# A change to a kernel

A Trainium2 kernel in raw Bass. Each change is traced through the code before it is run; then its result is given, and at the end why.

## The inputs

From the reference program:

~~~python
kernel_name = 'mk_decoder_postln_d1_seqx_r4_4fc5f6'
~~~

The reference program's inputs, by name, type and shape:

~~~text
x: float32 [2, 512, 1024]
ctx_4096: float32 [2, 1024, 1024]
L0_attn_wq: float32 [4096, 1024]
L0_attn_wk: float32 [1024, 1024]
L0_attn_wv: float32 [1024, 1024]
L0_attn_wo: float32 [1024, 4096]
L0_xattn_x1_scale: float32 [1]
L0_xattn_x1_zp: float32 [1]
L0_xattn_x2_scale: float32 [1]
L0_xattn_x2_zp: float32 [1]
L0_ffn_w_gate: float32 [2752, 1024]
L0_ffn_w_up: float32 [2752, 1024]
L0_ffn_w_down: float32 [1024, 2752]
~~~

## The kernel

This version passes the check below. Parts that the changes do not touch are left out, as marked.

~~~python
from contextlib import ExitStack
import concourse.bass as bass
from concourse import mybir
F32 = mybir.dt.float32
F32R = mybir.dt.float32r
BF16 = mybir.dt.bfloat16
U32 = mybir.dt.uint32
U8 = mybir.dt.uint8
I32 = mybir.dt.int32
ALU = mybir.AluOpType
ACT = mybir.ActivationFunctionType
AX_X = mybir.AxisListType.X
P = 128
BATCH, SEQ, DM = 2, 512, 1024
TOK = BATCH * SEQ
TILES = TOK // P
TPB = SEQ // P
DC = DM // P
HQ, HKV, HD = 32, 8, 128
GROUP = HQ // HKV
UNITS = GROUP * BATCH
# ... lines 22 to 27 left out
HALF = 512
NH = DM // HALF
SCALE = float(HD) ** -0.5
EPS = 1e-5
# ... lines 32 to 37 stand in the diff
PA11, PS2, PA12, PS3, PS1, PA22, PS4 = range(7)
PRODUCTS = (PA11, PS2, PA12, PS3, PS1, PA22, PS4)
FIRST_ORDER = (PA11, PS1, PA12, PS2, PS3, PA22, PS4)
OPENS = (PA11, PS2, PS1, PA22)
QUADS = (HQ + 2 * HKV) // 2
KH = DC // 2
# ... lines 44 to 48 left out
EARLY_GU, EARLY_D = 2, 8
# ... lines 50 to 56 stand in the diff
    if not isinstance(count, int) or count > 0:
        engine.wait_ge(semaphore, count)
def build(nc, x_rows, x_cols, w_att, ctx_rows, x1_scale, x1_zp, x2_scale, x2_zp, w_gu, w_down, out):
    with ExitStack() as stack:
# ... lines 61 to 63 left out
        def place(name, shape, dtype, offset=None):
            size = 4 if dtype in (F32, F32R, U32) else 2 if dtype == BF16 else 1
# ... lines 66 to 87 left out
        general = place("general", [P, 1], I32)
# ... lines 89 to 191 left out
        y_sign = place("y_sign", [P, NH, HALF], F32, fast(84))
# ... lines 193 to 271 left out
        ctx_loaded = [sem("ctx_loaded0"), sem("ctx_loaded1")]
        ctx_scaled = sem("ctx_scaled")
        ctx_rounded = sem("ctx_rounded")
        ctx_quant = sem("ctx_quant")
# ... lines 276 to 294 left out
        x2_copied = sem("x2_copied")
# ... lines 296 to 367 left out
        k_rows = nc.dram_tensor("k_rows", (HKV, BATCH, P, SEQ), F32).ap()
        v_rows = nc.dram_tensor("v_rows", (HKV, BATCH, P, SEQ), F32).ap()
        q_rows = nc.dram_tensor("q_rows", (HKV, GROUP, BATCH, P, SEQ), F32).ap()
        wo_high = nc.dram_tensor("wo_high", (HKV + 1, GROUP, P, DM), F32).ap()
        wo_low = nc.dram_tensor("wo_low", (HKV + 1, GROUP, P, DM), F32).ap()
# ... lines 373 to 375 left out
            return ap[:, c, :]
# ... lines 377 to 384 stand in the diff
        BLOCKS = (PA11, PA12, PS3, PS2, PS1, PA22, PS4)
# ... lines 386 to 519 left out
        def g_operand(k):
            if k in (G1, G2):
                rows = slice(int(k == G2) * KH, (int(k == G2) + 1) * KH)
# ... lines 523 to 546 left out
        def _(sp):
# ... lines 548 to 588 left out
            def load_out(g, half):
                cols = slice(half * HALF, (half + 1) * HALF)
# ... lines 591 to 633 left out
            def slot(g, j, first, last):
                if not (last and j + 2 >= UNITS):
                    load_query(g, j + 2)
                if first and j < 6:
                    for event in SLOT_PRODUCTS[j]:
                        keep(*late_product(event))
                if j % GROUP == 0 and not (last and j):
                    load_key(g, j // GROUP + 1)
                if j % GROUP == 1 and not (last and j > GROUP):
                    load_value(g, j // GROUP + 1)
                if j == 4:
                    load_out(g, 0)
                if j == 6:
                    load_out(g, 1)
                if first and j in (4, 5):
                    sp.wait_ge(prod_done, last_product((PS1, PA22)[j - 4]))
                    for tile in range((j - 4) * TPB, (j - 3) * TPB):
                        sp.dma_start(resid[:, tile, :], x_rows[tile]).then_inc(x_loaded[j - 4], 16)
# ... lines 652 to 659 stand in the diff
                tiles_slot(g, j, first, last)
# ... lines 661 to 799 left out
        def _(pe):
# ... lines 801 to 907 left out
            def turn_values(g, b):
                pe.wait_ge(v_loaded, g * BATCH * 16 + (b * 16 + 16))
                wait(pe, p_low, g * UNITS + b * GROUP)
                for a in range(TPB):
                    last = pe.transpose(turn_ps[:, a * P:(a + 1) * P], v_raw[:, a * P:(a + 1) * P], ident[:, :])
                last.then_inc(vt_done, 1)
            def out_product(m, into, t, half):
                b, rows = t // TPB, slice(t % TPB * P, (t % TPB + 1) * P)
# ... lines 916 to 938 left out
            def out_tile(t):
                if t == TPB:
                    pe.wait_ge(o_low, HKV * UNITS)
                for half in range(NH):
                    m = OUT_BLOCKS - 2 * (TILES - t) + half
                    pe.wait_ge(y_added, m - 1)
                    out_product(m, y_ps[1 + half], t, half)
# ... lines 946 to 951 stand in the diff
                else:
# ... lines 953 to 957 left out
                if not first or j >= 1:
# ... lines 959 to 966 stand in the diff
                pe.wait_ge(merged, HKV * UNITS)
# ... lines 968 to 974 left out
            def turn_quantised(t):
                pe.wait_ge(x_quant, t + 1)
                if t == 0:
                    pe.wait_ge(p_low, HKV * UNITS)
# ... lines 979 to 982 left out
            def cross(t):
                pe.wait_ge(xq_ready, t + 1)
                if t == 0:
                    pe.wait_ge(o_low, HKV * UNITS)
# ... lines 987 to 1001 left out
            def turn_x2(t, general):
                pe.wait_ge(ln_done[1], t + 1)
                wait(pe, x2_copied, t if general else min(t, TPB))
                if not general:
                    wait(pe, x2_taken, t - TPB)
                if t == 0:
                    pe.wait_ge(sum_ready, BATCH)
                for c in range(DC):
                    last = pe.transpose(bank(2 + c // 4)[:, (c % 4) * P:(c % 4 + 1) * P],
# ... lines 1011 to 1020 stand in the diff
                    cross(i - 3)
# ... lines 1022 to 1041 left out
            with pe.Fori(1, HKV - 1) as g:
                for j in range(UNITS):
                    slot_of(g, j, False, False)
            g = HKV - 1
            for j in range(UNITS):
                slot_of(g, j, False, True)
            out_tile(2)
            turn_probs(g, 7)
            sum_context(0, 0)
# ... lines 1051 to 1062 stand in the diff
                for c in range(KH):
                    pe.matmul(dst, w[:, c * P:(c + 1) * P], chunk(xh, c), start=(start and c == 0), stop=False, skip_group_check=True)
# ... lines 1065 to 1074 left out
            def chunk_products(n, parity, loads, order):
                first = isinstance(n, int) and n == G_FIRST
                for k, m, p in order:
                    if k == G1:
                        pe.wait_ge(gq_loaded[p], loads)
# ... lines 1080 to 1122 left out
            def gate_up(pair, m):
# ... lines 1124 to 1127 left out
                rows = slice(b * SEQ, (b + 1) * SEQ)
# ... lines 1129 to 1138 left out
            def down(part, c, slot, start, stop):
                pe.wait_ge(d_low, c + (part * FC + 1))
                pe.wait_ge(inter_ready, c + (part * FC + 1))
                for t in range(TPB):
                    rows = xt_h[:, slot, t * P:(t + 1) * P]
                    for half in range(NH):
# ... lines 1145 to 1149 left out
                        cols = slice(half * HALF, (half + 1) * HALF)
                        pe.matmul(bank(t * NH + half), rows, w_h[:, slot, cols], start=start, stop=False)
                        last = pe.matmul(bank(t * NH + half), rows, w_l[:, slot, cols], start=False, stop=stop)
                    if stop:
                        last.then_inc(down_done, 1)
                if not stop:
# ... lines 1156 to 1178 stand in the diff
                left_rest(4, gq[1][:, 0, :], 3)
# ... lines 1180 to 1205 left out
                with pe.Fori(1, TILES // 2) as r:
# ... lines 1207 to 1213 stand in the diff
                pe.wait_ge(shift_ready, TILES)
# ... lines 1215 to 1231 left out
        def _(act):
# ... lines 1233 to 1277 left out
            def value_high(g, b):
                act.wait_ge(vt_done, g * BATCH + (b + 1))
                wait(act, pv_done, g * UNITS + (b - 1) * GROUP)
                act.activation(v_h[b][:, :, :], qt(turn_ps), ACT.Copy).then_inc(v_high, 1)
# ... lines 1282 to 1309 left out
            def sums_high_pair(g, j):
                n = g * UNITS + j
                par, b, h = unit(j)
                if h == 0:
                    act.wait_ge(wo_done, g * 16 + (j // GROUP - 1) * 8)
# ... lines 1315 to 1336 left out
            def scale_context(k, odd, loads):
                act.wait_ge(ctx_loaded[odd], loads * 16)
                act.activation(ctx_raw[:, :], ctx_raw[:, :], ACT.Relu,
                               bias=param(Z2), scale=param(R2)).then_inc(ctx_scaled, 1)
            def quantise_context(k, odd):
                act.wait_ge(ctx_rounded, k + 1)
                act.activation(ctx_q[:, k if isinstance(k, int) else bass.ds(k, 1), :], ctx_raw[:, :], ACT.Identity,
                               bias=param(UNROUND)).then_inc(ctx_quant, 1)
            def slot_of(g, j, first, last):
                events = SLOT_PRODUCTS[j] if first and j < 6 else ()
                def late(event):
# ... lines 1348 to 1353 stand in the diff
                    quantise_context(k, odd)
# ... lines 1355 to 1368 left out
                if j % GROUP == 2 and not (last and j > GROUP):
# ... lines 1370 to 1377 stand in the diff
                if not first:
# ... lines 1379 to 1462 left out
            def copy_turned(t):
                act.wait_ge(xq_turned, t + 1)
                wait(act, cross_done, t - 1)
                act.activation(x_qt[:, t % 2], bank(4).bitcast(BF16).rearrange("p (c q) -> p c q", c=DC),
                               ACT.Copy).then_inc(xq_ready, 1)
# ... lines 1468 to 1471 left out
            def columns_high(t):
                act.wait_ge(x2_turned, t + 1)
                if t == 0:
                    act.wait_ge(ctx_quant, BATCH * KC)
                act.activation(xt_h[:, :, t * P:(t + 1) * P], ps[:, 2:4, :].rearrange("p a (c q) -> p (a c) q", q=P),
                               ACT.Copy)
            def columns_whole(t):
                wait(act, x2_low, t)
                act.activation(x2_whole[:, :, :], ps[:, 2:4, :].rearrange("p a (c q) -> p (a c) q", q=P),
                               ACT.Copy).then_inc(x2_copied, 1)
            def left_high(t):
                act.wait_ge(x2_turned, t + 1)
                if t == 0:
                    act.wait_ge(ctx_quant, BATCH * KC)
                act.activation(xb_h[:, :, t * P:(t + 1) * P], ps[:, 2:4, :].rearrange("p a (c q) -> p (a c) q", q=P),
                               ACT.Copy)
            def left_whole(t):
                act.activation(xb_raw[:, :, t * P:(t + 1) * P], ps[:, 2:4, :].rearrange("p a (c q) -> p (a c) q", q=P),
                               ACT.Copy).then_inc(x2_copied, 1)
            def right_high(t):
                act.wait_ge(x2_turned, t + 1)
                cols = slice((t - TPB) * P, (t - TPB + 1) * P)
                act.activation(x22_h[:, :, cols], bank(3).rearrange("p (c q) -> p c q", q=P), ACT.Copy).then_inc(x22_high, 1)
            def mixed_high(t, of, to, n, made):
                cols = slice((t - TPB) * P, (t - TPB + 1) * P)
                act.wait_ge(t_made, (t - TPB) * 4 + made)
                act.activation(t_h[:, to * KH:(to + n) * KH, cols], t_f[:, of * KH:(of + n) * KH, cols], ACT.Copy).then_inc(t_high, 1)
            def keep_early(k, source):
                act.wait_ge(half_done, k + 1)
                if k == 0:
                    act.wait_ge(x_quant, TILES)
# ... lines 1503 to 1529 stand in the diff
                        root(0, i)
                    normed(1, i - 4)
                    return
                if i < TILES + 4:
# ... lines 1534 to 1540 stand in the diff
                mixed_high(t, T3L, T3H, 2, 4)
            def slot(i):
                if 4 <= i < TILES + 4:
# ... lines 1544 to 1568 stand in the diff
                act.activation(u_act[:, e, :], source, ACT.Silu, scale=param(SIZE_G128)).then_inc(u_silu, 1)
# ... lines 1570 to 1584 left out
            def early_units():
# ... lines 1586 to 1597 left out
                unit_store(C1_LEFT, 1, 1, 0)
# ... lines 1599 to 1608 stand in the diff
                act.wait_ge(g_done, g_at(n, G1))
                wait(act, u3_made, g_count(n) - 1)
                act.activation(c_p1[:, :], g_bank(parity, G1), ACT.Copy).then_inc(p1_kept, 1)
# ... lines 1612 to 1617 left out
            def chunk_units(n, parity):
                unit_size(left(n - 1), 1)
                keep_p1(n, parity)
# ... lines 1621 to 1678 left out
            def down_high(part, c, i, slot, fresh):
# ... lines 1680 to 1689 left out
                act.activation(w_h[:, slot, :], w_raw[:, i, :], ACT.Copy).then_inc(d_high, 1)
                if part == 0 and fresh:
                    act.wait_ge(inter_done, 2 * FC)
                act.activation(xt_h[:, slot, 0:SEQ], inter_g[:, c, part * SEQ:(part + 1) * SEQ], ACT.Identity,
# ... lines 1694 to 1699 left out
            def general_root(n):
                act.wait_ge(g_var, n + 1)
# ... lines 1702 to 1708 stand in the diff
                left_silu(G_FIRST, 0)
# ... lines 1710 to 1716 left out
                for t in range(TILES):
# ... lines 1718 to 1723 left out
                    if t > 0:
# ... lines 1725 to 1731 stand in the diff
                    for i in range(2):
# ... lines 1733 to 1757 left out
        def _(pool):
# ... lines 1759 to 1847 left out
            with pool.Fori(1, HKV - 1) as g:
                for j in range(UNITS):
                    slot_of(g, j, False, False)
            for j in range(UNITS):
                slot_of(HKV - 1, j, False, True)
            def quantise_rows(t):
                pool.wait_ge(x_rounded, t + 1)
                wait(pool, xq_turned, t - 1)
                pool.tensor_scalar(x_q[:, t % 2, :], x_scaled[:, t % 2, :], 1.0, -(ROUND + CENTRE), ALU.mult,
                                   ALU.add).then_inc(x_quant, 1)
            def mixed_low(t, of, to, n, high, made):
                cols = slice((t - TPB) * P, (t - TPB + 1) * P)
                pool.wait_ge(t_high, (t - TPB) * 3 + high)
                pool.wait_ge(t_made, (t - TPB) * 4 + made)
# ... lines 1862 to 1881 stand in the diff
                    t = i - 2
                    pool.wait_ge(x_scaled_done, t + 1)
                    pool.wait_ge(sum_ready, t // TPB + 1)
                    pool.tensor_tensor(resid[:, t, :], resid[:, t, :], ctx_sum[:, t // TPB, :], ALU.add).then_inc(x1_columns, 1)
                if 3 <= i < TILES + 3:
                    t = i - 3
                    pool.wait_ge(shift_ready, t + 1)
                    pool.wait_ge(x1_columns, t + 1)
                    pool.tensor_scalar(resid[:, t, :], resid[:, t, :], 1.0, shift[:, t % 2, :], ALU.mult,
                                       ALU.add).then_inc(x1_moved, 1)
            mask_probs(HKV - 1, 7)
            for i in range(2, FIRST_SLOT + 1):
                quantise_rows(i - 2)
                slot(i, False)
            def rest_of_slots(end, general):
                for i in range(FIRST_SLOT + 1, end):
                    if i < TILES + 2:
                        quantise_rows(i - 2)
                    slot(i, general)
# ... lines 1901 to 1904 left out
            def third_sum(n, parity, loads):
                pool.wait_ge(gq_loaded[parity], loads)
                if not isinstance(n, int) or n > G_FIRST + 1:
                    pool.wait_ge(g_done, g_at(n - 2, G7))
                pool.tensor_tensor(sum_of(parity, S3_SLOT), weight_quarter(parity, 0, 0), weight_quarter(parity, 1, 0),
                                   ALU.subtract).then_inc(ws_made, 1)
            def second_sum(n, parity):
# ... lines 1912 to 1914 left out
                pool.tensor_tensor(sum_of(parity, S2_SLOT), weight_quarter(parity, 1, 1), plain(sum_of(parity, S3_SLOT)),
                                   ALU.subtract).then_inc(ws_made, 1)
            def first_sum(n, parity):
                if not isinstance(n, int) or n > G_FIRST:
                    pool.wait_ge(g_done, g_at(n - 1, G5))
                pool.tensor_tensor(sum_of(parity, S1_SLOT), weight_quarter(parity, 1, 0), weight_quarter(parity, 1, 1),
                                   ALU.add).then_inc(ws_made, 1)
            def fourth_sum(n, parity):
# ... lines 1923 to 1925 left out
                pool.tensor_tensor(sum_of(parity, S4_SLOT), weight_quarter(parity, 0, 1), plain(sum_of(parity, S2_SLOT)),
                                   ALU.subtract).then_inc(ws_made, 1)
            def sums_between(n, parity, loads):
# ... lines 1929 to 1931 left out
                if loads is not None:
                    pool.wait_ge(u_signed, left(n - 1) + 1)
                    third_sum(n + 1, 1 - parity, loads)
                    pool.wait_ge(u_product, right(n - 1) + 1)
                    second_sum(n + 1, 1 - parity)
            def gate_up_low(slot, i, f):
                pool.wait_ge(f_high, f + 1)
                pool.tensor_tensor(w_l[:, slot, :], w_raw[:, i, :], w_h[:, slot, :].bitcast(F32),
                                   ALU.subtract).then_inc(f_low, 1)
            def down_low(part, c, i, slot):
                pool.wait_ge(d_high, c + (part * FC + 1))
                pool.tensor_tensor(w_l[:, slot, :], w_raw[:, i, :], w_h[:, slot, :].bitcast(F32),
# ... lines 1944 to 1950 stand in the diff
                second_sum(2, 0)
# ... lines 1952 to 1956 left out
                with pool.Fori(2, G_LAST // 2) as r:
                    for odd in range(2):
# ... lines 1959 to 1965 stand in the diff
                        gate_up_low(f, f % 2, pair * 4 + f)
# ... lines 1967 to 1976 left out
        def _(dve):
            def x_sums(i, c):
                if i == PS1:
                    dve.tensor_tensor(chunk(xf_l[PS1], c), x_raw(X12, c), x_raw(X11, c), ALU.subtract).then_inc(x_sum, 1)
                    return
                if i == PS3:
                    dve.wait_ge(x_low, x_count(X12, c))
                    dve.tensor_tensor(x_raw(X12, c), x_raw(X22, c), x_raw(X12, c), ALU.subtract).then_inc(x_sum, 1)
                if i == PS2:
                    dve.wait_ge(x_sum, KH + 3 * c + 1)
                    dve.tensor_tensor(chunk(xf_l[PS2], c), chunk(xf_l[PS3], c), x_raw(X11, c), ALU.add).then_inc(x_sum, 1)
                if i == PA22:
                    dve.wait_ge(x_sum, KH + 3 * c + 2)
                    dve.tensor_tensor(chunk(xf_l[PA22], c), x_raw(X21, c), chunk(xf_l[PS2], c), ALU.subtract).then_inc(x_sum, 1)
            def x_rest(block, c):
                h, l = x_operand(block)
                dve.wait_ge(x_high, x_count(block, c))
                dve.tensor_tensor(chunk(l, c), x_raw(block, c), plain(chunk(h, c)), ALU.subtract).then_inc(x_low, 1)
            def x_sum_rest(i, c):
                dve.wait_ge(x_high, operand_count(i, c))
                dve.tensor_tensor(chunk(xo_l[i], c), chunk(xf_l[i], c), plain(chunk(xo_h[i], c)), ALU.subtract).then_inc(x_low, 1)
# ... lines 1998 to 2055 left out
            def value_low(g, b):
                dve.wait_ge(v_high, g * BATCH + (b + 1))
                dve.tensor_tensor(v_l[b][:, :, :], qt(turn_ps), plain(v_h[b][:, :, :]), ALU.subtract).then_inc(v_low, 1)
# ... lines 2059 to 2085 left out
            def sums_low_pair(g, j):
                n = g * UNITS + j
                par, b, h = unit(j)
                for i in range(2):
                    rows = slice(i * 2 * P, (i + 1) * 2 * P)
# ... lines 2091 to 2093 left out
            def add_product(m, source, t, half):
                cols = slice(half * HALF, (half + 1) * HALF)
# ... lines 2096 to 2104 left out
            def add_half(t, half):
                add_product(OUT_BLOCKS - 2 * (TILES - t) + half, y_ps[1 + half], t, half)
            def find_sizes():
                dve.memset(misfits[:, :], 0.0).then_inc(size_step, 1)
                dve.wait_ge(sample_loaded, 48)
                dve.scalar_tensor_tensor(out=sample[:, :, :], in0=sample[:, :, :], scalar=-1.0, in1=sample[:, :, :],
                                         op0=ALU.mult, op1=ALU.max).then_inc(size_step, 1)
# ... lines 2112 to 2116 left out
                dve.tensor_scalar(param(SIZE_D128), param(SIZE_D), 128.0, None, ALU.mult).then_inc(sizes_ready, 1)
            def add_misfits(n, s):
                dve.wait_ge(fu_checked, n + 1)
                wait(dve, fu_added, n)
                dve.tensor_tensor(misfits[:, 0:1], misfits[:, 0:1], misfits[:, 1 + s % 2:2 + s % 2], ALU.add).then_inc(fu_added, 1)
            def check_tile(g, s):
# ... lines 2123 to 2128 left out
                dve.scalar_tensor_tensor(out=raw, in0=unit, scalar=param(SIZE_G + size_of(s)), in1=raw, op0=ALU.mult,
                                         op1=ALU.not_equal, accum_out=misfits[:, 1 + s % 2:2 + s % 2]).then_inc(fu_checked, 1)
            def round_context(k, odd):
                dve.wait_ge(ctx_scaled, k + 1)
                dve.tensor_scalar(ctx_raw[:, :], ctx_raw[:, :], QMAX, ROUND, ALU.min,
                                  ALU.add).then_inc(ctx_rounded, 1)
            def slot_of(g, j, first, last):
                events = SLOT_PRODUCTS[j] if first and j < 6 else ()
                def late(event):
# ... lines 2138 to 2143 stand in the diff
                    add_slot(g, j, 0, last)
# ... lines 2145 to 2153 left out
                if not first or j >= 1:
# ... lines 2155 to 2162 stand in the diff
                    round_context(k, odd)
# ... lines 2164 to 2250 left out
            def ln_half(k, t, half):
                if 0 <= t < TILES:
                    if half == 0:
                        wait(dve, ln_done[k], t - 1)
                    cols = slice(half * HALF, (half + 1) * HALF)
# ... lines 2256 to 2282 left out
            def round_rows(t):
                dve.wait_ge(x_scaled_done, t + 1)
                dve.tensor_scalar(x_scaled[:, t % 2, :], x_scaled[:, t % 2, :], QMAX, ROUND, ALU.min,
                                  ALU.add).then_inc(x_rounded, 1)
            def cross_add(t):
                dve.wait_ge(cross_done, t + 1)
                dve.wait_ge(x1_moved, t + 1)
                dve.scalar_tensor_tensor(out=resid[:, t, :], in0=ps[:, 0:2, :].rearrange("p a n -> p (a n)"),
                                         scalar=param(S12), in1=resid[:, t, :], op0=ALU.mult,
                                         op1=ALU.add).then_inc(cross_added, 1)
                dve.wait_ge(cross_added, t + 1)
            def choose_path():
                dve.wait_ge(misfit_sum, 1)
                dve.tensor_scalar(general[:, :], bank(0)[:, 0:1], 1.0, None, ALU.min).then_inc(path_chosen, 1)
            def columns_low(t):
                dve.wait_ge(x2_copied, t + 1)
                rows = slice(t * P, (t + 1) * P)
                dve.tensor_tensor(xt_l[:, :, rows], x2_whole[:, :, :], xt_h[:, :, rows].bitcast(F32),
                                  ALU.subtract).then_inc(x2_low, 1)
            def mix_columns(t):
                s = t - TPB
                cols = slice(s * P, (s + 1) * P)
                raw1, raw2 = xb_raw[:, 0:KH, cols], xb_raw[:, KH:DC, cols]
                mixed = [t_part(t_f, k)[:, :, cols] for k in (T1L, T2L, T3L, T4L)]
                x12, x22 = (bank(k).rearrange("p (c q) -> p c q", q=P) for k in (2, 3))
                dve.wait_ge(x2_turned, t + 1)
                dve.wait_ge(x2_low, s + 1)
                dve.tensor_tensor(mixed[0], x12, raw1, ALU.subtract).then_inc(t_made, 1)
                dve.wait_ge(t_made, s * 4 + 1)
                dve.wait_ge(x22_high, s + 1)
                dve.tensor_tensor(mixed[1], x22, mixed[0], ALU.subtract).then_inc(t_made, 1)
                dve.wait_ge(t_made, s * 4 + 2)
                dve.tensor_tensor(mixed[2], mixed[1], raw1, ALU.subtract).then_inc(t_made, 1)
                dve.tensor_tensor(mixed[3], raw2, mixed[1], ALU.subtract).then_inc(t_made, 1)
                dve.tensor_tensor(x22_l[:, :, cols], x22, plain(x22_h[:, :, cols]), ALU.subtract).then_inc(x2_taken, 1)
                if t == TILES - 1:
                    dve.wait_ge(t_high, TPB * 3)
# ... lines 2320 to 2326 stand in the diff
                ln_link(0, i - 1, 0)
                ln_half(1, i - 4, 0)
                ln_link(0, i - 1, 1)
# ... lines 2330 to 2341 stand in the diff
                if i < TILES:
                    dve.wait_ge(y_added, TILE_ADDED[i])
                ln_half(0, i, 0)
                ln_link(1, i - 4, 1)
                ln_half(0, i, 1)
                ln_link(1, i - 4, 2)
                ln_variance(0, i)
                ln_link(1, i - 4, 3)
# ... lines 2350 to 2372 stand in the diff
            def rounded_up(dst, rounded, sizes):
                return dve.scalar_tensor_tensor(out=dst, in0=rounded, scalar=ROUND, in1=sizes, op0=ALU.subtract, op1=ALU.is_gt)
            def integer_part(dst, rounded, up):
                return dve.scalar_tensor_tensor(out=dst, in0=rounded, scalar=ROUND, in1=up, op0=ALU.subtract, op1=ALU.subtract)
            def with_sign(dst, sizes, signed):
                return dve.scalar_tensor_tensor(out=dst.bitcast(U32), in0=signed.bitcast(U32), scalar=0x80000000,
                                                in1=sizes.bitcast(U32), op0=ALU.bitwise_and, op1=ALU.bitwise_or)
            def unit_product(u, e, up):
                dve.wait_ge(u_silu, u + 1)
                dve.scalar_tensor_tensor(out=u_val[:, e, :], in0=up, scalar=param(SIZE_U), in1=u_act[:, e, :],
                                         op0=ALU.mult, op1=ALU.mult).then_inc(u_product, 1)
            def joined_product(u, e, source):
                dve.wait_ge(u_silu, u + 1)
                dve.wait_ge(u_signed, u - 1)
                dve.scalar_tensor_tensor(out=u_val[P - REST:P, e, :], in0=source[REST:P, :],
                                         scalar=param(SIZE_U)[REST:P, :], in1=u_act[P - REST:P, e, :],
                                         op0=ALU.mult, op1=ALU.mult).then_inc(u_product, 1)
            def unit_truncate(u, e):
                sizes = u_size[:, e, :]
                def then(k, instruction):
                    instruction.then_inc(u_step, 1)
                    dve.wait_ge(u_step, u * U_STEPS + k)
                dve.wait_ge(u_sized, u + 1)
                halves = sizes.bitcast(U32)
                then(1, dve.tensor_scalar(sizes, sizes, 0.25, HALVES - 0.25, ALU.max, ALU.add))
                then(2, dve.tensor_scalar(halves, halves, 1, 1, ALU.logical_shift_right, ALU.logical_shift_left))
                dve.scalar_tensor_tensor(out=sizes, in0=sizes, scalar=HALVES, in1=u_act[:, e, :], op0=ALU.subtract,
                                         op1=ALU.mult).then_inc(u_signed, 1)
            def early_add(k, source):
                whole = {0: 6, 1: 7, 2: 8, 3: 9, 4: 10}[k]
                dst = early[:, k, :] if k < 4 else c_j[:, :]
                dve.wait_ge(whole_done, whole)
                dve.wait_ge(early_kept, k + 1)
                dve.tensor_tensor(dst, bank(source), dst, ALU.add).then_inc(early_added, 1)
            def early_units():
# ... lines 2408 to 2421 left out
                unit_product(C0_RIGHT, 1, early[:, 1, :])
# ... lines 2423 to 2428 stand in the diff
                dve.wait_ge(g_done, g_at(n, G6))
                dve.wait_ge(p1_kept, g_count(n))
                wait(dve, u_silu, right(n) - 3)
                dve.tensor_tensor(c_u2[:, parity, :], g_bank(parity, G6), c_p1[:, :], ALU.add).then_inc(u2_made, 1)
            def third_sum2(n, parity):
                dve.wait_ge(g_done, g_at(n, G7))
                dve.tensor_tensor(c_u3[:, :], g_bank(parity, G7), c_p1[:, :], ALU.add).then_inc(u3_made, 1)
            def right_up(n, parity, dst):
                dve.wait_ge(g_done, g_at(n, G5))
                dve.wait_ge(u3_made, g_count(n))
                dve.tensor_tensor(dst[:, :], g_bank(parity, G5), c_u3[:, :], ALU.add).then_inc(up_right, 1)
            def left_up(n, parity, dst):
                dve.wait_ge(g_done, g_at(n, G4))
                dve.wait_ge(u3_made, g_count(n))
                dve.tensor_tensor(dst[:, :], g_bank(parity, G4), c_u3[:, :], ALU.add).then_inc(up_left, 1)
            def right_gate(n, parity):
                dve.wait_ge(g_done, g_at(n, G3))
                dve.wait_ge(u2_made, g_count(n))
                dve.tensor_tensor(c_u2[:, parity, :], g_bank(parity, G3), c_u2[:, parity, :], ALU.add).then_inc(gate_right, 1)
            def chunk_units(n, parity):
# ... lines 2449 to 2451 left out
                second_sum2(n, parity)
# ... lines 2453 to 2459 left out
            def last_units():
                n = G_LAST
# ... lines 2462 to 2469 stand in the diff
                unit_product(UNIT_20_LEFT, 0, c_p1[:, :])
# ... lines 2471 to 2484 left out
            def unit_finish(t, half):
                n = t * NH + half
                cols = slice(half * HALF, (half + 1) * HALF)
                sizes, rounded, whole = y_size[:, half, :], y_round[:, half, :], y_int[:, half, :]
                def then(k, instruction):
                    instruction.then_inc(y_step, 1)
                    if half == 0:
# ... lines 2492 to 2501 stand in the diff
                if half == 0:
# ... lines 2503 to 2505 left out
            def truncate(pair, m):
                n = pair * 4 + m
                dve.wait_ge(silu_done, n + 1)
                dve.tensor_tensor(act_v[:, m % 2, :], silu[:, m % 2, :], bank(2 * m + 1), ALU.mult).then_inc(v_done, 1)
                dve.wait_ge(v_done, n + 1)
                def then(k, instruction):
                    instruction.then_inc(trunc_step, 1)
                    dve.wait_ge(trunc_step, n * TRUNC_STEPS + k)
                then(1, size(act_a[:, :], act_v[:, m % 2, :]))
# ... lines 2515 to 2526 left out
            def finish(n, t):
                def then(k, instruction):
                    instruction.then_inc(trunc_step, 1)
                    dve.wait_ge(trunc_step, 2 * FC * TRUNC_STEPS + n * (DN_STEPS + G_STEPS) + k)
# ... lines 2531 to 2548 left out
                dve.tensor_scalar(var, small[:, 13:14], EPS, None, ALU.add).then_inc(g_var, 1)
                dve.wait_ge(g_root, n + 1)
                after(3, dve.reciprocal(r0, root))
                after(4, dve.scalar_tensor_tensor(out=sq, in0=r0, scalar=r0, in1=var, op0=ALU.mult, op1=ALU.mult))
                after(5, dve.tensor_scalar(corr, sq, -0.5, 1.5, ALU.mult, ALU.add))
                after(6, dve.tensor_tensor(inv, r0, corr, ALU.mult))
# ... lines 2555 to 2564 stand in the diff
                chunk_units(3, 1)
# ... lines 2566 to 2578 left out
                dve.wait_ge(ln_scale[2], TILES)
# ... lines 2580 to 2586 stand in the diff
                with dve.Fori(1, FC // 2) as pair:
# ... lines 2588 to 2631 left out
~~~

## The check

Each version is built for the chip and then run in the instruction-level simulator with its race detector on. The run must end, and the outputs must be finite and agree with the reference within bounds. A version can fail by a data race, a semaphore race, a deadlock, NaN or inf, wrong values, a read of memory that it has not written, or a refusal by the build. The simulator fills memory that was never written with NaN and refuses most reads of bytes that still belong to an earlier tile. The race detector takes semaphore waits and drains, with what follows from them, as order. Queue order serves between TensorE's matmuls and transposes, except in the row-tile case below; on another engine it does not order a compute instruction's write after an earlier compute instruction's read, whatever the distance. It also counts as data races, when nothing orders them, two engines on one PSUM bank and 32-partition quadrant, reads included; two matmuls from different row tiles of one tiling mode into one bank and quadrant; and two Pool instructions in which different Q7 cores both read or both write the same 16 partitions, the cores being counted from each operand's start partition. A wait on an engine's compute instruction covers its earlier compute instructions. Most reads of SBUF or PSUM bytes last written under another tensor's name are refused, padding included.

## Change 1, to the kernel above

~~~diff
--- before.py
+++ after.py
@@ -32,6 +32,7 @@
 MASKED = -3.0e38
 ROUND = 12582912.0
 HALVES = 4194304.0
+WIDE_HALVES = 6291456.0
 QMAX = 255.0
 LOW_BY_POOL = 6
 CENTRE = 128.0
@@ -50,7 +51,7 @@
 EARLY = EARLY_GU + EARLY_D
 U_TILES = 3 * FC
 D_NEAR = 6
-FIRST_SLOT = 5
+FIRST_SLOT = 6
 G1, G2, G3, G4, G5, G6, G7 = range(7)
 G_FIRST, G_LAST = 2, FC - 2
 def wait(engine, semaphore, count):
@@ -377,8 +378,8 @@
         def contexts(g, j, first, last):
             if not first and not last and j in (1, 3):
                 return [(g * 2 + (j // 2 - 2), j // 2, g)]
-            if last and 1 <= j <= 4:
-                k = 2 * (HKV - 2) + j - 1
+            if last and j > 0 and j % 2 == 1:
+                k = 2 * (HKV - 2) + j // 2
                 return [(k, k % 2, k // 2 + 1)]
             return []
         X11, X12, X21, X22 = range(4)
@@ -652,8 +653,8 @@
                 if first and j == 7:
                     for i, source in ((S1, x1_scale), (Z1, x1_zp), (S2, x2_scale), (Z2, x2_zp)):
                         sp.dma_start(param(i), source.rearrange("(a b) -> a b", a=1).to_broadcast([P, 1])).then_inc(prm_loaded, 16)
-                if last and j in (0, 2, 3, 4):
-                    k = 2 * (HKV - 2) + max(j - 1, 0)
+                if last and j % 2 == 0:
+                    k = 2 * (HKV - 2) + j // 2
                     load_context(k, k % 2)
                 if not first and not last and j in (0, 2):
                     load_context(g * 2 + (j // 2 - 2), j // 2)
@@ -946,6 +947,8 @@
             def slot_of(g, j, first, last):
                 early = first and j < 6
                 scores(g, j)
+                if j % GROUP == 1:
+                    turn_values(g, j // GROUP)
                 if early:
                     for event in SLOT_PRODUCTS[j]:
                         product(*late_product(event))
@@ -959,8 +962,6 @@
                     turn_probs(g, j - 1)
                 if not early:
                     out_slot(g, j, 1, last)
-                if j % GROUP == 0:
-                    turn_values(g, j // GROUP)
             def sum_context(b, half):
                 pe.wait_ge(ctx_quant, (b + 1) * KC)
                 pe.wait_ge(cur_copied, HKV * UNITS)
@@ -1011,10 +1012,10 @@
                                         resid[:, t, c * P:(c + 1) * P], ident[:, :])
                 last.then_inc(x2_turned, 1)
             def slot(i, general=False):
-                if i + 2 < TILES:
-                    out_tile(i + 2)
-                if 5 <= i < TILES + 5:
-                    turn_x2(i - 5, general)
+                if 3 <= i < TILES - 1:
+                    out_tile(i + 1)
+                if 6 <= i < TILES + 6:
+                    turn_x2(i - 6, general)
                 if 2 <= i < TILES + 2:
                     turn_quantised(i - 2)
                 if 3 <= i < TILES + 3:
@@ -1051,12 +1052,13 @@
             sum_context(0, 1)
             out_tile(3)
             values_pair(g, 6)
+            slot(2)
             sum_context(1, 0)
             sum_context(1, 1)
             pe.wait_ge(misfit_row, 1)
             pe.wait_ge(y_added, OUT_BLOCKS - 12)
             pe.matmul(bank(0)[:, 0:1], ones_bf[:, :], misfit[:, :], start=True, stop=True).then_inc(misfit_sum, 1)
-            for i in range(2, FIRST_SLOT):
+            for i in range(3, FIRST_SLOT):
                 slot(i)
             def half_product(dst, w, operand, start):
                 xh, xl = operand
@@ -1156,23 +1158,23 @@
                     last.then_inc(d_used, 1)
             path = choose(pe)
             with pe.If(path == 0):
-                for i in range(FIRST_SLOT, TILES + 2):
+                for i in range(FIRST_SLOT, TILES + 3):
                     slot(i)
                 pe.wait_ge(y_added, OUT_BLOCKS)
                 pe.wait_ge(x2_low, TPB)
                 pe.wait_ge(gq_loaded[0], 32)
                 first_half(6, gq[0][:, 0, :])
                 first_half(7, gq[0][:, 1, :])
-                slot(TILES + 2)
+                slot(TILES + 3)
                 left_rest(6, gq[0][:, 0, :], 1)
                 left_rest(7, gq[0][:, 1, :], 2)
-                slot(TILES + 3)
+                slot(TILES + 4)
                 pe.wait_ge(xq_ready, TILES)
                 pe.wait_ge(shift_ready, TILES)
                 pe.wait_ge(gq_loaded[1], 32)
                 first_half(4, gq[1][:, 0, :])
                 first_half(5, gq[1][:, 1, :])
-                slot(TILES + 4)
+                slot(TILES + 5)
                 pe.wait_ge(cross_added, TILES)
                 pe.wait_ge(jw_loaded, 16)
                 first_half(0, jw)
@@ -1207,7 +1209,7 @@
                     for k in range(2):
                         down_tile(r * 2 + k, k, False)
             with pe.Else():
-                for i in range(FIRST_SLOT, TILES + 5):
+                for i in range(FIRST_SLOT, TILES + 6):
                     slot(i, True)
                 pe.wait_ge(y_added, OUT_BLOCKS)
                 pe.wait_ge(xq_ready, TILES)
@@ -1348,6 +1350,8 @@
                     n, i = late_product(event)
                     behind(n, i, n + 1, (n + 1) // 2, (n + 1) % 2, n + 1 < QUADS)
                 copy_current(g, j)
+                if j % GROUP == 1:
+                    value_high(g, j // GROUP)
                 if not (last and j == UNITS - 1):
                     query_high(g, j + 1)
                 for k, odd, loads in contexts(g, j - 1, first, last):
@@ -1370,8 +1374,6 @@
                     if first and j == 2:
                         act.wait_ge(w_low, block_count(QUADS - 2, PS4))
                     key_high(g, j // GROUP + 1)
-                if j % GROUP == 0:
-                    value_high(g, j // GROUP)
                 for k, odd, loads in contexts(g, j, first, last):
                     act.wait_ge(prm_ready, 1)
                     scale_context(k, odd, loads)
@@ -1503,27 +1505,33 @@
                 dst = early[:, k, :] if k < 4 else c_j[:, :]
                 act.activation(dst, bank(source), ACT.Copy).then_inc(early_kept, 1)
             def fast_slot(i):
-                t = i - 5
+                t = i - 6
+                without_out = i >= TILES - 1
+                if i == TILES + 3:
+                    keep_early(0, 6)
+                    keep_early(1, 7)
+                if i == TILES + 5:
+                    keep_early(2, 4)
+                    keep_early(3, 5)
+                if without_out:
+                    if t < TPB:
+                        left_high(t)
+                    else:
+                        right_high(t)
+                    if i < TILES + 2:
+                        copy_turned(i - 2)
                 if i < TILES + 4:
                     root(1, i - 4)
                 if i < TILES + 1:
                     normed(0, i - 1)
-                if t < TPB:
+                if not without_out:
                     left_high(t)
-                else:
-                    right_high(t)
                 if i < TILES + 3:
                     row_shift(i - 3)
                 if i < TILES + 1:
                     scale_rows(i - 1)
-                if i < TILES + 2:
+                if not without_out:
                     copy_turned(i - 2)
-                if i == TILES + 2:
-                    keep_early(0, 6)
-                    keep_early(1, 7)
-                if i == TILES + 4:
-                    keep_early(2, 4)
-                    keep_early(3, 5)
                 if t < TPB:
                     left_whole(t)
                     if i < TILES:
@@ -1534,7 +1542,7 @@
                     normed(1, i - 4)
                 mixed_high(t, T1L, T1H, 1, 1)
                 mixed_high(t, T2L, T2H, 1, 2)
-                if i == TILES + 4:
+                if i == TILES + 5:
                     act.wait_ge(xq_turned, TILES)
                     keep_early(4, 0)
                     act.activation(ln[:, 0, 21:22], ln[:, 0, 20:21], ACT.Silu)
@@ -1544,25 +1552,28 @@
                     root(1, i - 4)
                 if 1 <= i < TILES + 1:
                     normed(0, i - 1)
-                if 5 <= i < TILES + 5:
-                    columns_high(i - 5)
+                if 6 <= i < TILES + 6:
+                    columns_high(i - 6)
                 if 3 <= i < TILES + 3:
                     row_shift(i - 3)
                 if 1 <= i < TILES + 1:
                     scale_rows(i - 1)
                 if 2 <= i < TILES + 2:
                     copy_turned(i - 2)
-                if 5 <= i < TILES + 5:
-                    columns_whole(i - 5)
+                if 6 <= i < TILES + 6:
+                    columns_whole(i - 6)
                 if i < TILES:
                     root(0, i)
                 if 4 <= i < TILES + 4:
                     normed(1, i - 4)
             g = HKV - 1
+            for k, odd, loads in contexts(g, UNITS - 1, False, True):
+                quantise_context(k, odd)
+            slot(0)
             probs_high(g, 7)
-            slot(0)
+            slot(1)
             sums_high_pair(g, 6)
-            for i in range(1, FIRST_SLOT):
+            for i in range(2, FIRST_SLOT):
                 slot(i)
             def unit_silu(u, e, source):
                 wait(act, u_signed, u - 1)
@@ -1599,10 +1610,10 @@
                 act.wait_ge(early_added, 1)
                 unit_silu(C0_RIGHT, 1, early[:, 0, :])
                 unit_size(C0_RIGHT, 1)
+                keep_p1(G_FIRST, 0)
                 unit_store(J_LEFT, 0, FC - 1, 0)
                 act.wait_ge(early_added, 3)
                 unit_silu(C1_RIGHT, 0, early[:, 2, :])
-                keep_p1(G_FIRST, 0)
                 unit_size(C1_RIGHT, 0)
                 unit_store(C0_RIGHT, 1, 0, 1)
             def keep_p1(n, parity):
@@ -1702,7 +1713,7 @@
                 act.activation(ln[:, 0, 15:16], ln[:, 0, 14:15], ACT.Sqrt).then_inc(g_root, 1)
             path = choose(act)
             with act.If(path == 0):
-                for i in range(FIRST_SLOT, TILES + 5):
+                for i in range(FIRST_SLOT, TILES + 6):
                     fast_slot(i)
                 early_units()
                 unit_store(C1_RIGHT, 0, 1, 1)
@@ -1725,7 +1736,7 @@
                         normed(2, t - 1)
                 root(2, TILES - 1)
             with act.Else():
-                for i in range(FIRST_SLOT, TILES + 5):
+                for i in range(FIRST_SLOT, TILES + 6):
                     slot(i)
                 act.wait_ge(wo_done, OUT_BLOCKS)
                 for c in range(2):
@@ -1862,20 +1873,20 @@
                 pool.tensor_tensor(t_l[:, of * KH:(of + n) * KH, cols], t_f[:, of * KH:(of + n) * KH, cols],
                                    plain(t_h[:, to * KH:(to + n) * KH, cols]), ALU.subtract).then_inc(t_low, 1)
             def slot(i, general):
-                if not general and 6 <= i < TPB + 6:
-                    cols = slice((i - 6) * P, (i - 5) * P)
-                    pool.wait_ge(x2_copied, i - 5)
+                if not general and 7 <= i < TPB + 7:
+                    cols = slice((i - 7) * P, (i - 6) * P)
+                    pool.wait_ge(x2_copied, i - 6)
                     pool.tensor_tensor(xb_l[:, :, cols], xb_raw[:, :, cols], plain(xb_h[:, :, cols]),
                                        ALU.subtract).then_inc(x2_low, 1)
-                if not general and TPB + 6 <= i < TILES + 6:
-                    t = i - 6
+                if not general and TPB + 7 <= i < TILES + 7:
+                    t = i - 7
                     mixed_low(t, T1L, T1H, 1, 1, 2)
                     mixed_low(t, T2L, T2H, 1, 2, 4)
                     if t < TILES - 1:
                         mixed_low(t, T3L, T3H, 2, 3, 4)
-                if general and 6 <= i < LOW_BY_POOL + 6:
-                    rows = slice((i - 6) * P, (i - 5) * P)
-                    pool.wait_ge(x2_copied, i - 5)
+                if general and 7 <= i < LOW_BY_POOL + 7:
+                    rows = slice((i - 7) * P, (i - 6) * P)
+                    pool.wait_ge(x2_copied, i - 6)
                     pool.tensor_tensor(xt_l[:, :, rows], x2_whole[:, :, :], xt_h[:, :, rows].bitcast(F32),
                                        ALU.subtract).then_inc(x2_low, 1)
                 if 2 <= i < TILES + 2:
@@ -1944,7 +1955,7 @@
                                    ALU.subtract).then_inc(d_low, 1)
             path = choose(pool)
             with pool.If(path == 0):
-                rest_of_slots(TILES + 6, False)
+                rest_of_slots(TILES + 7, False)
                 pool.wait_ge(x2_kept, 16 * TILES)
                 pool.wait_ge(x2_turned, TILES)
                 third_sum(2, 0, 64)
@@ -1959,7 +1970,7 @@
                         sums_between(r * 2 + odd, odd, r * 32 + (32 + 32 * odd))
                 sums_between(G_LAST, 0, None)
             with pool.Else():
-                rest_of_slots(max(LOW_BY_POOL + 6, TILES + 3), True)
+                rest_of_slots(max(LOW_BY_POOL + 7, TILES + 3), True)
                 pool.wait_ge(cross_done, TILES)
                 with pool.Fori(0, PAIRS) as pair:
                     for f in range(4):
@@ -2138,6 +2149,8 @@
                     n, i = late_product(event)
                     behind(n, i, n + 1, (n + 1) // 2, (n + 1) % 2, n + 1 < QUADS)
                 softmax_bias(g, j)
+                if j % GROUP == 1:
+                    value_low(g, j // GROUP)
                 for event in events[:1]:
                     late(event)
                 if not events:
@@ -2155,8 +2168,6 @@
                     probs_low(g, j - 1)
                 if not events:
                     add_slot(g, j, 1, last)
-                if j % GROUP == 0:
-                    value_low(g, j // GROUP)
                 if not first and j == UNITS - 1:
                     check_tile(g, EARLY + j)
                 for k, odd, loads in contexts(g, j, first, last):
@@ -2320,7 +2331,7 @@
                     dve.tensor_tensor(t_l[:, T3L * KH:(T3L + 2) * KH, cols], t_f[:, T3L * KH:(T3L + 2) * KH, cols],
                                       plain(t_h[:, T3H * KH:(T3H + 2) * KH, cols]), ALU.subtract).then_inc(x2_taken, 1)
             def slot(i, general=False):
-                if i == 2:
+                if i == 3:
                     choose_path()
                 if 4 <= i < TILES + 4:
                     cross_add(i - 4)
@@ -2330,12 +2341,12 @@
                 ln_half(1, i - 4, 1)
                 ln_link(0, i - 1, 2)
                 ln_variance(1, i - 4)
-                if i == 2:
+                if i == 3:
                     context_sums(1)
                 ln_link(0, i - 1, 3)
                 for half in range(NH):
-                    if 2 <= i < TILES - 2:
-                        add_half(i + 2, half)
+                    if 3 <= i < TILES - 1:
+                        add_half(i + 1, half)
                     if half == 0:
                         ln_link(0, i - 1, 4)
                 ln_link(1, i - 4, 0)
@@ -2350,23 +2361,24 @@
                 ln_link(1, i - 4, 4)
                 if 1 <= i < TILES + 1:
                     round_rows(i - 1)
-                if general and LOW_BY_POOL + 5 <= i < TILES + 5:
-                    columns_low(i - 5)
-                if not general and TPB + 5 <= i < TILES + 5:
-                    mix_columns(i - 5)
+                if general and LOW_BY_POOL + 6 <= i < TILES + 6:
+                    columns_low(i - 6)
+                if not general and TPB + 6 <= i < TILES + 6:
+                    mix_columns(i - 6)
             dve.wait_ge(fu_checked, U_TILES)
             dve.wait_ge(fu_added, U_TILES - 1)
             dve.tensor_reduce(misfit[:, :], misfits[:, :], AX_X, ALU.max).then_inc(misfit_row, 1)
             g = HKV - 1
+            slot(0)
             for half in range(NH):
                 add_half(2, half)
             probs_low(g, 7)
+            slot(1)
             context_sums(0)
-            slot(0)
             for half in range(NH):
                 add_half(3, half)
             sums_low_pair(g, 6)
-            for i in range(1, FIRST_SLOT):
+            for i in range(2, FIRST_SLOT):
                 slot(i)
             def size(dst, value):
                 return dve.scalar_tensor_tensor(out=dst, in0=value, scalar=-1.0, in1=value, op0=ALU.mult, op1=ALU.max)
@@ -2423,6 +2435,7 @@
                 early_add(2, 2)
                 early_add(3, 3)
                 unit_truncate(C0_RIGHT, 1)
+                second_sum2(G_FIRST, 0)
                 dve.wait_ge(early_added, 4)
                 unit_product(C1_RIGHT, 0, early[:, 3, :])
             def second_sum2(n, parity):
@@ -2462,8 +2475,8 @@
                 left_up(n - 1, 1, c_u3)
                 dve.wait_ge(up_left, g_count(n) - 1)
                 unit_product(left(n - 1), 1, c_u3[:, :])
+                second_sum2(n, 0)
                 unit_truncate(left(n - 1), 1)
-                second_sum2(n, 0)
                 third_sum2(n, 0)
                 left_up(n, 0, c_p1)
                 dve.wait_ge(up_left, g_count(n))
@@ -2492,10 +2505,12 @@
                         ln_link(2, t - 1, k - 1)
                     dve.wait_ge(y_step, n * Y_STEPS + k)
                 dve.wait_ge(y_read, n + 1)
-                then(1, dve.tensor_scalar(rounded, sizes, 128.0, ROUND, ALU.min, ALU.add))
-                then(2, rounded_up(whole, rounded, sizes))
-                then(3, integer_part(whole, rounded, whole))
-                then(4, dve.tensor_tensor(whole, whole, y_sign[:, half, :], ALU.mult))
+                halves = rounded.bitcast(U32)
+                then(1, dve.tensor_scalar(rounded, sizes, 128.0, -0.25, ALU.min, ALU.add))
+                then(2, dve.tensor_scalar(rounded, rounded, WIDE_HALVES, None, ALU.add))
+                then(3, dve.tensor_scalar(halves, halves, 1, 1, ALU.logical_shift_right, ALU.logical_shift_left))
+                then(4, dve.scalar_tensor_tensor(out=whole, in0=rounded, scalar=WIDE_HALVES, in1=y_sign[:, half, :],
+                                                 op0=ALU.subtract, op1=ALU.mult))
                 dve.wait_ge(x2_back[t // TPB], 16 * TPB)
                 dve.scalar_tensor_tensor(out=rows2[:, t, cols], in0=whole, scalar=127.0, in1=rows2[:, t, cols],
                                          op0=ALU.min, op1=ALU.add).then_inc(y_added2, 1)
@@ -2555,10 +2570,9 @@
                 dve.tensor_scalar(x, x, mean, inv, ALU.subtract, ALU.mult).then_inc(rows_done, 1)
             path = choose(dve)
             with dve.If(path == 0):
-                for i in range(FIRST_SLOT, TILES + 5):
+                for i in range(FIRST_SLOT, TILES + 6):
                     slot(i)
                 early_units()
-                second_sum2(G_FIRST, 0)
                 unit_truncate(C1_RIGHT, 0)
                 third_sum2(G_FIRST, 0)
                 right_up(G_FIRST, 0, c_low)
@@ -2580,7 +2594,7 @@
                 dve.tensor_scalar(rows2[:, t, :], rows2[:, t, :], ln_of(2, t)[:, 19:20], ln_of(2, t)[:, 20:21], ALU.mult,
                                   ALU.add).then_inc(ln_done[2], 1)
             with dve.Else():
-                for i in range(FIRST_SLOT, TILES + 5):
+                for i in range(FIRST_SLOT, TILES + 6):
                     slot(i, True)
                 for m in range(4):
                     truncate(0, m)
~~~

### Trace

1. Hunks in order.
 - New constant `WIDE_HALVES`. `FIRST_SLOT` goes from 5 to 6.
 - `contexts` and the SP load: in the last group, contexts 12..15 load at j=0,2,4,6 and are scaled at j=1,3,5,7 (`ctx_raw`, `ctx_loaded`).
 - `turn_values`, `value_high` and `value_low` move from the end of slots j=0,4 to the start of j=1,5 (`turn_ps`, `vt_done`, `v_high`, `v_low`).
 - PE `slot`: `out_tile(i + 1)` for i=3..6, `turn_x2(i - 6)`. PE `slot(2)` comes before `sum_context(1, ..)`, and the path ends shift by one.
 - ACT: `fast_slot` is reordered, `slot` shifted, one extra `quantise_context` added, slots 0 and 1 moved earlier, `keep_p1` earlier.
 - Pool: low halves of x2 one slot later.
 - DVE: `choose_path` and `context_sums(1)` at slot 3, `add_half(i + 1)`, slots 0 and 1 earlier, `second_sum2` earlier.
 - `unit_finish`: new truncation on `y_round`, `y_int`, `y_sign`.

2. Contexts. Middle groups 1..6 give k = 2g-2 and 2g-1, so 0..11. The last group at j=1 gives k = 12+0, odd 0, loads 7; at j=7 k=15, odd 1, loads 8. Even contexts loaded before number 6, so the seventh load is k=12, as waited. ACT quantises `contexts(g, j - 1, ..)`, which leaves k=15 for after slot 7. The new loop `contexts(g, UNITS - 1, False, True)` performs it, and `round_context(15)` stands in DVE slot 7. `sum_context(1)` waits for 16 and gets 16.

3. Can SP block on the single `ctx_raw`? At j=2 it would wait at most for context 12, quantised in ACT slot 2. ACT slot 2 prepares query 3, loaded in SP slot 1. At j=6 context 14 is quantised in ACT slot 6 and query 7 was requested in SP slot 5. No cycle.

4. Values. `turn_values(g, 0)` waits `p_low` g*8, and the last turned probabilities are unit 7 of the previous group, turned in slot 0. At slot 5 the wait is g*8+4, and `turn_probs(g, 3)` ran in slot 4. The next `turn_probs(g, 0)` still follows the value turn on PE. ACT places `value_high` after `copy_current(g, j)`; DVE places `value_low` after `softmax_bias`. PE has issued `scores(g, j)` before the turn. SP's `load_value(g, 1)` at j=1 follows `load_query(g, 3)`, so the later value turn starves no query.
 `value_high` b=0 waits `pv_done` g*8-4, past the earlier group's users of `v_h[0]`; b=1 waits g*8. These counts remain right.

5. Tail start. ACT `slot(0)` runs `root(0,0)` and needs DVE `slot(0)`, now before `add_half(2)`. DVE `slot(0)` needs only tile 0, added earlier. ACT then does `probs_high(g,7)`, DVE `add_half(2)` and `probs_low(g,7)`. PE `out_tile(2)` and `turn_probs(g,7)` depend on neither slot 1. In slot 1 ACT does `normed(0,0)`, `scale_rows(0)`, `root(0,1)`; DVE does the links and `round_rows(0)`. Each awaits an earlier step of the other.
 PE `slot(2)` only turns quantised tile 0: `x_quant` 1 comes from Pool `quantise_rows(0)`, which needs `x_rounded` 1 from DVE `slot(1)`. DVE `slot(1)` does not need PE `slot(2)`. No deadlock.

6. Output tiles. PE slots 3..6 give tiles 4..7; DVE `3 <= i < TILES - 1` adds tiles 4..7. DVE slot 4 begins `ln_half(0, 4)`, awaiting tile 4, added in slot 3. Slot 7 takes tile 7, added in slot 6. The chain keeps one slot of distance.

7. Bank 0. The misfit matmul writes `bank(0)[:, 0:1]`; `choose_path` reads it, now at DVE slot 3. `cross(0)` at PE slot 3 writes banks 0 and 1. Is the read still before that write? Formerly PE slot 3 had `out_tile(5)`, whose second half waits `y_added` >= OUT_BLOCKS-6, covering tile 4's additions in DVE slot 2, behind `choose_path`. Now PE slot 3 has `out_tile(4)`, m = OUT_BLOCKS-8 and -7, waiting at most OUT_BLOCKS-8, which is tile 3, added before DVE slot 2. `turn_quantised(1)` waits `x_quant` 2, derived from `round_rows(1)` in DVE slot 2. `xq_ready` 1 comes from ACT slot 2. None covers DVE slot 3.
 The old implicit order is therefore gone. An explicit wait could stand in `cross`: its lines 987 to 1001 are left out. The `t == 0` branch has an explicit `o_low` wait although `out_tile(4)` already implies it, so `cross` states its bank conditions itself. This stays the main open point.

8. Context sums. `sum_context(1)` follows PE slot 2, and DVE `context_sums(1)` in slot 3 is ahead of the additions of tile 4. `turn_x2(0)` waits `sum_ready` 2 at slot 6. Pool asks for `sum_ready` 2 first at t=4, slot 6. The old `turn_quantised(0)` had no visible `sum_ready` wait, and its visible result is bank 4.

9. x2 shift. `turn_x2(t)` is in slot t+6 on PE, ACT `left_high`, `right_high` and `columns_high` in t+6, DVE mixing in t+6, Pool `xb_l` in t+7. Ends are TILES+6 for ACT and DVE and, on the fast path, TILES+7 for Pool. PE's fast path covers 6..10, then 11, 12, 13; the last turns tile 7. `turn_x2(5)` in slot 11 awaits `x2_taken` 1 from DVE slot 10.
 In `fast_slot(7)`, `left_high(1)` waits PE slot 7, which awaits `ln_done[1]` 2. `normed(1, 1)` was in ACT slot 5. Moving `left_high` ahead of `root(1, 3)` makes no cycle.

10. `keep_early`. At ACT slot 11 it awaits `first_half(6)` and `first_half(7)`, issued before PE slot 11. Those need `x2_low` 4, from Pool slot 10, needing ACT slot 9. At slot 13 it awaits `first_half(4)` and `first_half(5)`, which need `xq_ready` 8 (ACT slot 9) and `shift_ready` 8 (ACT slot 10). Both are earlier.

11. Early units. `keep_p1(G_FIRST, 0)` waits `u3_made` 0 and G1. DVE issues `early_add(2)` and `early_add(3)` before `second_sum2`, so ACT's `early_added` 3 is not held up. `second_sum2` is removed from after `early_units()`, leaving one per chunk. In `last_units` it precedes a truncation with the same `u_silu` bound.

12. Truncation. WIDE_HALVES is 1.5*2^22, where the spacing is 0.5. For size 0, W-0.25 ties to even W. For n, n-0.25 ties to n. For n+0.5, the tie goes to n. For just under n+1, the sum rounds to n+0.5, and shifting right and left clears that bit to n. At 128 the result is 128, later capped by 127. The integer shift immediates match `unit_truncate`; the Trainium skill's raw-bit section (DVE scalar operands page) says shifts are exact on the lane.
 Four steps remain, each closed by `dve.wait_ge(y_step, ..)`, so in-place updates of `y_round` are ordered. Step 4 is the first write of `whole`, and it reads `y_sign`.

13. Weighing. All counts, ends and arithmetic close. The riskiest access is `cross(0)` into bank 0 against the `choose_path` read, whose former chain is lost. Only left-out lines of `cross` can close it, and its `t == 0` branch suggests explicit waits. The forecast is a pass with real doubt; the alternative is a PSUM data race.

Verdict before the run: it passes the check (chance of passing: 60 in 100).

### Result

The version passed the check. It also gave the right result on a Trainium2 chip.

## Why change 1 passed

A near version failed with a data race:

~~~text
RaceCondition: Single-core race (core 0)
WRITE(ctx_raw_157) without proper synchronization with prior op READ(ctx_raw_157) which is Activation instruction #839, but this WRITE is only synchronized with Activation instructions through #838. The current op is SDMA packets on HWDGE queue of SP (qSPDynamicHW) engines 0,1,2,3,4,5,6,7,8,9,10,11,12,13,14,15 (#518 on engine 0).
Prior Instruction I-7387 : ACT Activation wait:S[ctx_rounded]>=12 out=[dt.bfloat16@ctx_q_156_set+11264:[[16384, 128], [1, 1024]]] in=[dt.float32@ctx_raw_157_set:[[1024, 128], [1, 1024]], dt.float32@prm_55_set+20:[[24, 128], [1, 1]], 1, 0] func=ActivationFunctionType.Identity  update:S[ctx_quant]++1
[cut]
~~~

From that version to this one:

~~~diff
--- before.py
+++ after.py
@@ -379,5 +379,5 @@
             if not first and not last and j in (1, 3):
                 return [(g * 2 + (j // 2 - 2), j // 2, g)]
-            if last and j % 2 == 1:
+            if last and j > 0 and j % 2 == 1:
                 k = 2 * (HKV - 2) + j // 2
                 return [(k, k % 2, k // 2 + 1)]
~~~

The fragile place is the ACT call `contexts(g, j - 1, first, last)`. At j=0 it passes -1. In Python `-1 % 2 == 1` holds, and `-1 // 2` is -1. Without `j > 0`, the last group therefore returns k = 2 * (8 - 2) - 1 = 11 and ACT runs `quantise_context(11, 1)` again. The middle group 6 had already quantised context 11: it is scaled at j=3 and quantised at j=4.

The message shows this instruction: `wait:S[ctx_rounded]>=12` is k + 1, and the output offset 11264 is 11 * 1024. It is a thirteenth increment of `ctx_quant` and one more read of the single `ctx_raw`. SP's j=0 load, likely `load_context(12, 0)`, overwrites that buffer. It is ordered only through Activation #838, while the extra read is #839. The wait inside `load_context` is left out; likely it counts the twelve legitimate quantisations.

With `if last and j > 0 and j % 2 == 1`, the call at -1 returns an empty list. Contexts 12, 13 and 14 are quantised at j=2, 4 and 6, and 15 in the added loop after slot 7. That makes 12 + 4 = 16, as `sum_context(1, ..)` waits for. The old `1 <= j <= 4` excluded -1 as well. The rule deciding the near case is Python's modulo in the code; the missing order comes from the message.

The trace in hindsight. The pass rested on steps 2 to 12, but the real risk was not reached. Step 2 named `contexts(g, j - 1, ..)` and counted 16 correctly, yet never evaluated the call at j=0, so the work of `j > 0` went unexplained.

Step 13 is false in "Only left-out lines of `cross` can close it": lines of `out_product` and `turn_quantised`, which run before `cross(0)` in PE slot 3, are left out too. The bank 0 doubt of step 7 rested on unprinted lines; the simulator pass settles that the checker found no race there, though not which line orders the pair.

To carry over. When a range test on a slot index becomes a parity test, evaluate every shifted call such as `j - 1` at the first trip: Python gives -1 an odd remainder, which here repeats a read of a single buffer that the next load overwrites.
